# A change to a kernel

A Trainium2 kernel in raw Bass. Each change is traced through the code before it is run; then its result is given, and at the end why.

## The inputs

From the reference program:

~~~python
kernel_name = 'mk_audio_tower_d2_tok_audfeat768_r4_2b9d48'
~~~

The reference program's inputs, by name, type and shape:

~~~text
x: float32 [64, 256, 192]
L0_tok_w: float32 [192, 192]
L0_attn_time_decay: float32 [192]
L0_attn_time_first: float32 [192]
L0_attn_time_mix_k: float32 [1, 1, 192]
L0_attn_time_mix_v: float32 [1, 1, 192]
L0_attn_time_mix_r: float32 [1, 1, 192]
L0_attn_Wk: float32 [192, 192]
L0_attn_Wv: float32 [192, 192]
L0_attn_Wr: float32 [192, 192]
L0_attn_Wo: float32 [192, 192]
L0_ffn_in_weight: float32 [768, 192]
L0_ffn_in_bias: float32 [768]
L0_ffn_out_weight: float32 [768, 192]
L1_attn_Wq: float32 [192, 192]
L1_attn_Wk: float32 [192, 192]
L1_attn_bk: float32 [192]
L1_attn_Wv: float32 [192, 192]
L1_attn_bv: float32 [192]
L1_attn_gq: float32 [192]
L1_attn_gk: float32 [192]
L1_attn_Wo: float32 [192, 192]
L1_attn_bo: float32 [192]
L1_ffn_router_w: float32 [8, 192]
L1_ffn_w1: float32 [8, 192, 768]
L1_ffn_b1: float32 [8, 768]
L1_ffn_w2: float32 [8, 768, 192]
L1_ffn_b2: float32 [8, 192]
~~~

## The kernel

This version passes the check below. Parts that the changes do not touch are left out, as marked.

~~~python
from contextlib import ExitStack
import concourse.bass as bass
from concourse import mybir
ALU = mybir.AluOpType
ACT = mybir.ActivationFunctionType
AX = mybir.AxisListType
F32 = mybir.dt.float32
F32R = mybir.dt.float32r
BF16 = mybir.dt.bfloat16
U32 = mybir.dt.uint32
I32 = mybir.dt.int32
P = 128
# ... lines 13 to 15 left out
class Chain:
    def __init__(self, engine, sem, per_round):
        self.engine, self.sem, self.per_round = engine, sem, per_round
    def begin(self, r, n=0):
        self.base, self.n = r * self.per_round, n
    def link(self, ins, alone=None):
        self.n += 1
        ins.then_inc(self.sem, 1)
        self.engine.wait_ge(self.sem, self.base + self.n)
        if alone:
            alone(self.engine)
    def end(self):
        assert self.n == self.per_round, (self.n, self.per_round)
def build_tower(nc, a, out):
    NB, T2, C = a["x"].shape
    T = T2 // 2
    F = a["L0_ffn_upT"].shape[1]
    E = a["L1_ffn_routerT"].shape[1]
# ... lines 34 to 36 left out
    NG = NB // G
    N = G * T
    SEG, M = G + G // 2, N + N // 2
    SIDES = ((slice(0, G), slice(0, N)), (slice(G, SEG), slice(N, M)))
    FM = F // P
    HJ, HC = 4, HEADS // 4
    ET = 512
    ES = ET // P
    REGION = NB * T + ET
    NF, EH = NB * T * 2 // ET, ET // 2
    NT = NF + E - 1
    MAXT = NB * T // ET
    EARLY = 4
    NFU, NU = NF - EARLY, NT - EARLY
    HB, LB = 2, 4
    CH = 128
    INFO = 8
    ROW = INFO + C + CL
# ... lines 55 to 59 left out
    b1_columns = nc.dram_tensor("b1_columns", (E * P, FM), F32).ap()
    with ExitStack() as ctx:
# ... lines 62 to 66 left out
        tile_exp = sb("tile_exp", [1, NT], I32)
# ... lines 68 to 71 left out
        def sg(name, shape, dt=F32):
            return towers.enter_context(nc.sbuf_tensor(name, shape, dt))
# ... lines 74 to 128 left out
        before = sg("before", [P, P], BF16)
# ... lines 130 to 189 left out
        most_off = sg("most_off", [1, EARLY])
        taken = sg("taken", [P, 2, E])
        n_seen = sg("n_seen", [P, E])
        begun = sg("begun", [P, 2, NU])
# ... lines 194 to 196 left out
        mth_i = sg("mth_i", [P, E, MAXT], I32)
        tile_i = sg("tile_i", [P, NU], I32)
        pair_i = sg("pair_i", [P, E // 2, 2], I32)
# ... lines 200 to 206 stand in the diff
        units = sg("units", [P, 2 * E])
        unit_end = sg("unit_end", [P, 2 * E])
        unit = sg("unit", [P, NU])
        place_in = sg("place_in", [P, NU])
        extra = sg("extra", [P, 1])
        extra2 = sg("extra2", [P, 1])
        nth_half = sg("nth_half", [P, E - 1])
        pair = sg("pair", [P, E])
        odd = sg("odd", [P, E])
        is_split = sg("is_split", [P, E - 1])
        is_half = sg("is_half", [P, NU])
        base_f = sg("base_f", [P, NU])
# ... lines 219 to 222 left out
        exp_f = sg("exp_f", [P, NU])
        off_f = sg("off_f", [P, NU])
        ok_f = sg("ok_f", [P, NU])
# ... lines 226 to 235 left out
        eb1 = ring(LB, "eb1", [P, FM])
        eb2 = ring(LB, "eb2", [P, C])
        etoken = ring(LB, "etoken", [P, ES], U32)
        eweight = ring(LB, "eweight", [P, ES])
        first_is = ring(LB, "first_is", [P, ES])
        ex = ring(LB, "ex", [P, ES, ROW])
# ... lines 242 to 247 left out
        names = """tok_in weights_in passed gaps_zeroed ident_ready pool_consts dve_consts
# ... lines 249 to 258 left out
            logits_psum picked_ready base_ready tokens_ready place_psum gap_ready egap_ready slots_ready scattered
            counts_psum pad_tile_ready pads_ready pads_stored first_ready counted table_ready
            b1_in b1_psum b1_ready b1_stored
            w_high w_low w2_split e_xT_psum x_high x_low e_up_psum e_hid e_hid_low e_down_psum
            e_picked e_y e_added
            d_wkv d_tok d_b d_c d_r d_qk d_v d_route d_init d_table d_exp d_w2
            p_a p_b p_c p_r p_qk p_count p_tok p_init""".split()
        S = {n: ctx.enter_context(nc.semaphore(n)) for n in names}
        e_w1 = [ctx.enter_context(nc.semaphore(f"e_w1_{b}")) for b in range(HB)]
        e_w2 = [ctx.enter_context(nc.semaphore(f"e_w2_{b}")) for b in range(HB)]
        e_bias = [ctx.enter_context(nc.semaphore(f"e_bias{b}")) for b in range(LB)]
        N_LOADS, SP_LOADS = 42, 33
        W1_LOADS, BIAS_LOADS = 3, 2
        e_rows_in = [ctx.enter_context(nc.semaphore(f"e_rows_in{b}")) for b in range(LB)]
        block = ctx.enter_context(nc.Block())
        def stand_alone(engine):
            engine.sem_inc(S["passed"], 1)
        def queries_bank(t):
            return ps[:, 7 if t == 0 else 3, 0:HC * P]
        def stages(i):
            if isinstance(i, int):
                return [i - n if 0 <= i - n < NG else None for n in range(-1, 5)]
            return [i - n for n in range(-1, 5)]
        def rounds(engine, round_):
            for i in range(-1, 5):
                round_(i)
            with engine.Fori(5, NG - 1) as i:
                round_(i)
            for i in range(NG - 1, NG + 4):
                round_(i)
        def expert_steps(engine, step, first):
            for j in range(first, LB):
                step((j // LB, j % LB))
            whole = (NF - 2) // LB
            with engine.Fori(1, whole) as i:
                for u in range(LB):
                    step((i, u))
            for j in range(whole * LB, NT + 1):
                step((j // LB, j % LB))
        def shift(t, d):
            i, u = t
            i, u = i + (u + d) // LB, (u + d) % LB
            if isinstance(i, int) and not 0 <= LB * i + u < NT:
                return None
            return (i, u)
# ... lines 304 to 310 stand in the diff
            return isinstance(i, int) and i == NG + 2
        def early(j):
            return (j // LB, j % LB)
        def rows_bank(t):
            return 2 if at_least(t, 1) else 0
        def subtiles(t):
            return ES if not isinstance(t[0], int) or number(t) < NF else ES // 2
        def rows_of(t):
            return subtiles(t) * P
        def added(t, d):
            j = number(t) + d + 1
            if not isinstance(t[0], int):
# ... lines 323 to 333 left out
        def _(sp):
# ... lines 335 to 361 left out
            bv = row(a["L1_attn_bv"]).to_broadcast([P, C])
            later += [(b_raw[:, 0:C // 2], bv[:, 0:C // 2]),
                      (b_raw[:, C // 2:C // 2 + C], row(a["L1_attn_bk"]).to_broadcast([P, C])),
# ... lines 365 to 376 left out
            def load_x(g):
                sp.wait_ge(S["a_stats"], g)
                sp.dma_start(xt[:, :, :], x_view[:, bass.ds(g * G, G), :]).then_inc(S["x_loaded"], 16)
            total_view = total.rearrange("(b p) c -> p b c", p=T)
            def store_h(g):
                sp.wait_ge(S["hF_ready"], G * (g + 1))
                sp.dma_start(total_view[:, bass.ds(g * G, G), :], resC[:, :, :]).then_inc(S["h_stored"], 16)
            def keep_h(g):
                sp.wait_ge(S["a_stats"], g + 1)
                if not isinstance(g, int) or g > 0:
# ... lines 387 to 394 left out
            with sp.Fori(3, NG - 1) as i:
# ... lines 396 to 398 left out
            keep_h(NG - 1)
            store_h(NG - 4)
            store_h(NG - 3)
            store_h(NG - 2)
# ... lines 403 to 406 left out
            for e in range(E):
                at = sp.value_load(pad_row[0:1, e:e + 1], min_val=e * REGION, max_val=(e + 1) * REGION - 2 * ET)
                for half in range(2):
                    sp.dma_start(rows_in[bass.ds(at + half * ET, ET), :].rearrange("(p s) c -> p s c", s=ES),
                                 pad_tile).then_inc(S["pads_stored"], 16)
            def load_rows(t):
                j, u = number(t), t[1]
                if at_least(t, LB):
                    sp.wait_ge(S["e_picked"], j - LB + 1)
                    sp.wait_ge(S["e_xT_psum"], j - LB + 1)
                at = sp.value_load(tile_row[0:1, bass.ds(j, 1)], min_val=0, max_val=E * REGION)
# ... lines 418 to 440 stand in the diff
            def e_step(t):
                if shift(t, 0):
                    load_rows(t)
                    load_weights(t)
            sp.wait_ge(S["first_ready"], 1)
            sp.wait_ge(S["b1_stored"], 16)
            load_weights(early(0))
            sp.wait_ge(S["scattered"], 16 * 2 * G * (NG - 1))
            load_rows(early(0))
            load_rows(early(1))
# ... lines 451 to 457 stand in the diff
            sp.wait_ge(S["scattered"], 16 * 2 * G * NG)
            sp.wait_ge(S["table_ready"], 1)
            expert_steps(sp, e_step, EARLY)
            sp.wait_ge(S["e_added"], added((0, NT - 1), 0))
        @block.tensor
        def _(pe):
# ... lines 464 to 471 left out
            def tokens_out(bank, xT, w):
# ... lines 473 to 475 left out
                def x(n, t, k):
                    at = k * N + (2 * n + t) * T
                    return xT[:, at:at + T]
# ... lines 479 to 503 left out
            def tokens_paired(bank, xT, w):
# ... lines 505 to 507 left out
                for n, t in tiles:
                    at = (2 * n + t) * T
                    nc.tensor.matmul(o(n, t), xT[:, at:at + T], w[:, 0, :], start=(t == 0), stop=False)
                for n, t in tiles:
                    at = N + t * T
# ... lines 513 to 661 left out
            def c_values(g, t, gb):
# ... lines 663 to 667 left out
                for pairs in (range(0, 4), range(4, HEADS // 2)):
                    for odd in range(2):
                        for n in pairs:
                            rows = 32 * (n % 4)
                            last = nc.tensor.matmul(ps[rows:rows + 32, 2, n // 4 * P:(n // 4 + 1) * P],
                                                    vpad[:, t % 2, n, 32 * odd:32 * odd + 32],
                                                    probs[:, t % 2, 2 * n + odd, :],
                                                    start=(odd == 0), stop=(odd == 1))
# ... lines 676 to 694 left out
            def r_places(g):
                pe.wait_ge(S["picked_ready"], g + 1)
                if not isinstance(g, int) or g > 0:
                    pe.wait_ge(S["base_ready"], g)
                def all_of(ap, n):
                    return ap.rearrange("p (o e) -> p o e", o=1).to_broadcast([P, n, E])
# ... lines 701 to 707 left out
            def e_transposes(t):
                j, u = number(t), t[1]
                pe.wait_ge(e_rows_in[u], (t[0] + 1) * 16)
                if at_least(t, 1):
                    pe.wait_ge(S["x_low"], j)
                    pe.wait_ge(S["e_hid"], FM * (j - 1) + 4)
                for s in range(subtiles(t)):
                    for k in range(2):
                        last = nc.tensor.transpose(ps[:, rows_bank(t) + k, s * P:(s + 1) * P],
                                                   ex[u][:, s, INFO + k * CH:INFO + (k + 1) * CH], ident[:, :])
                last.then_inc(S["e_xT_psum"], 1)
# ... lines 719 to 726 stand in the diff
                    if m >= 4:
                        pe.wait_ge(S["e_hid"], FM * j + m - 3)
                    if m == 3 and not at_least(t, 1):
                        pe.wait_ge(S["hF_ready"], G * NG)
# ... lines 731 to 736 left out
                    last.then_inc(S["e_up_psum"], 1)
            def e_down(t):
# ... lines 739 to 745 stand in the diff
                    pe.wait_ge(S["counted"], 1)
                for s in range(subtiles(t)):
                    q = slice(s * P, (s + 1) * P)
                    for m in range(FM):
# ... lines 750 to 754 left out
            def round_(i):
# ... lines 756 to 763 left out
                if last_round(i): e_transposes(early(0))
# ... lines 765 to 775 left out
                if last_round(i): e_up(early(0))
                if gr is not None: r_transposes(gr, gc)
                if last_round(i): e_transposes(early(1))
# ... lines 779 to 783 left out
                if last_round(i): e_up(early(1))
# ... lines 785 to 807 left out
            pe.wait_ge(S["slots_ready"], NG)
            counts(NG)
            e_down(early(0))
            def e_step(t):
# ... lines 812 to 819 left out
        def _(act):
# ... lines 821 to 935 left out
            def e_weights(t):
                b = t[1] % HB
                act.wait_ge(e_w1[b], uses(t) * 16 * W1_LOADS)
                if at_least(t, HB):
                    act.wait_ge(S["e_up_psum"], FM * (number(t) - HB + 1))
                nc.scalar.activation(w1_hi[b][:, :, :], w1_raw[b][:, :, :], ACT.Copy).then_inc(S["w_high"], 1)
            def e_rows(t):
                b = t[1] % HB
                act.wait_ge(S["e_xT_psum"], number(t) + 1)
                if at_least(t, HB):
                    act.wait_ge(S["e_up_psum"], FM * (number(t) - HB + 1))
                nc.scalar.activation(x_hl[b][:, :, 0:rows_of(t)], ps[:, rows_bank(t):rows_bank(t) + 2, 0:rows_of(t)],
                                     ACT.Copy).then_inc(S["x_high"], 1)
            def e_gelu(t, ms=range(FM)):
                j, u, b, n = number(t), t[1], t[1] % HB, rows_of(t)
                for m in ms:
                    act.wait_ge(S["e_up_psum"], FM * j + m + 1)
                    if m == 0:
                        act.wait_ge(e_bias[u], (t[0] + 1) * 16 * BIAS_LOADS)
# ... lines 955 to 959 left out
                    nc.scalar.activation(h_hi[b][:, m, 0:n], ps[:, m % 4, 0:n], ACT.Gelu,
                                         bias=eb1[u][:, m:m + 1]).then_inc(S["e_hid"], 1)
            def round_(i):
                gn, ga, gb, gc, gr, gs = stages(i)
# ... lines 964 to 978 left out
                if last_round(i): e_weights(early(0))
# ... lines 980 to 986 left out
                if last_round(i): e_weights(early(1))
# ... lines 988 to 991 left out
                if last_round(i): e_rows(early(0))
# ... lines 993 to 1005 left out
                if last_round(i): e_gelu(early(0), (0, 1))
                if gr is not None: r_out(gr)
                if last_round(i): e_gelu(early(0), (2, 3))
                if gr is not None: transposed(gr, "r", hTC, 4)
                if last_round(i): e_rows(early(1))
                if last_round(i): e_gelu(early(0), (4, 5))
# ... lines 1012 to 1024 left out
                *chunked(w_router, a["L1_ffn_routerT"]),
            ]
            for dst, src in loads:
# ... lines 1028 to 1034 stand in the diff
                if shift(t, 2):
                    e_weights(shift(t, 2))
                if shift(t, 1):
                    e_gelu(shift(t, 1))
                if shift(t, 2):
                    e_rows(shift(t, 2))
            expert_steps(act, e_step, 1)
        @block.gpsimd
        def _(pool):
            init = Chain(pool, S["p_init"], 13)
            init.begin(0)
# ... lines 1046 to 1059 left out
            init.link(nc.gpsimd.iota(mth_i[:, :, :], [[0, E], [ET, MAXT]], base=0, channel_multiplier=0))
            init.link(nc.gpsimd.iota(tile_i[:, :], [[1, NU]], base=0, channel_multiplier=0))
            init.link(nc.gpsimd.iota(pair_i[:, :, :], [[1, E // 2], [0, 2]], base=NFU, channel_multiplier=0))
            init.link(nc.gpsimd.iota(odd_i[:, :, :], [[0, E // 2], [EH, 2]], base=0, channel_multiplier=0))
            init.end()
            pool.sem_inc(S["pool_consts"], 1)
            count = Chain(pool, S["p_count"], 2)
            tokens = Chain(pool, S["p_tok"], 2)
            def rstd(g, name, out_, shift_, mv, n):
                chain = Chain(pool, S[f"p_{name}"], 2)
                chain.begin(g)
# ... lines 1071 to 1075 left out
                chain.end()
# ... lines 1077 to 1080 left out
            def r_count(g):
                if isinstance(g, int) and g == 0:
                    pool.wait_ge(S["dve_consts"], 1)
                count.begin(g)
# ... lines 1085 to 1088 left out
                count.end()
                nc.gpsimd.tensor_tensor(run_bf[:, :], run_bf[:, :], pair_sum[:, 0, :],
                                        ALU.add).then_inc(S["base_ready"], 1)
            def r_tokens(g):
                tokens.begin(g)
                if isinstance(g, int) and g == 0:
                    pool.wait_ge(S["weights_in"], 16 * N_LOADS)
                    pool.wait_ge(S["dve_consts"], 1)
                if not isinstance(g, int) or g > 0:
# ... lines 1098 to 1100 left out
                tokens.link(nc.gpsimd.tensor_scalar(token_f[:, :], token_f[:, :], float(N), None, ALU.add))
                tokens.end()
            def r_scatter(g):
                pool.wait_ge(S["slots_ready"], g + 1)
                pool.wait_ge(S["r_twice"], g + 1)
                if isinstance(g, int) and g == NG - 1:
                    pool.wait_ge(S["pads_stored"], 16 * (2 * E + 1))
                stand_alone(pool)
                for s in range(2):
                    for t in range(G):
                        n = s * G + t
                        nc.gpsimd.indirect_dma_start(
                            rows_in, bass.IndirectOffsetOnAxis(ap=slot_i[:, n:n + 1], axis=0),
# ... lines 1114 to 1120 stand in the diff
                                        ALU.subtract).then_inc(S["w_low"], 1)
            def e_add(t):
                j, u, b = number(t), t[1], t[1] % HB
                pool.wait_ge(S["e_y"], j + 1)
                if at_least(t, 1):
                    pool.wait_ge(S["e_added"], added(t, -1))
                stand_alone(pool)
                for s in range(subtiles(t)):
                    nc.gpsimd.indirect_dma_start(
                        total, bass.IndirectOffsetOnAxis(ap=etoken[u][:, s:s + 1], axis=0),
                        ey[b][:, s, :], None, bounds_check=NB * T - 1, oob_is_err=False,
                        compute_op=ALU.add).then_inc(S["e_added"], 16)
            def round_(i):
                _, ga, _, gc, gr, gs = stages(i)
                if gc is not None: rstd(gc, "b", rstdB[:, :], shiftB[:, :], mvB, G)
                if gs is not None: rstd(gs, "r", rstdR[:, :], shiftR[:, :], mvR, G)
# ... lines 1137 to 1143 stand in the diff
                if last_round(i): e_weights(early(0))
                if last_round(i): e_weights(early(1))
            rounds(pool, round_)
            def e_step(t):
                if shift(t, 2):
                    e_weights(shift(t, 2))
                if shift(t, -1):
                    e_add(shift(t, -1))
            pool.wait_ge(S["h_stored"], 16 * NG)
            expert_steps(pool, e_step, 1)
        @block.vector
        def _(dve):
            init = Chain(dve, S["d_init"], 9)
            def zeros():
                init.begin(0)
# ... lines 1159 to 1172 left out
            def constants():
                dve.wait_ge(S["weights_in"], 16 * N_LOADS)
                dve.wait_ge(S["pool_consts"], 1)
                for k, (segs, _) in enumerate(SIDES):
                    nc.vector.tensor_copy(decay[:, segs, :], chan[:, 0, k:k + 1].rearrange("p (s t) -> p s t", t=1)
                                          .to_broadcast([P, segs.stop - segs.start, T]))
                nc.vector.scalar_tensor_tensor(gamma[:, :], gam[:, 0, :], float(HD) ** -0.5, gam[:, 1, :],
# ... lines 1180 to 1196 left out
                init.link(nc.vector.tensor_tensor(b_qkv[:, :], b_raw[:, :], b_less[:, 2:3].to_broadcast([P, 2 * C]),
# ... lines 1198 to 1347 left out
            def c_values(g, t):
                vch.begin(g, t)
                dve.wait_ge(S["exp_ready"], 2 * (G * g + t + 1))
                vch.link(nc.vector.reciprocal(rsums[:, t, :], psums[:, t, :]))
                nc.vector.tensor_tensor(
# ... lines 1353 to 1355 left out
                    .to_broadcast([P, HEADS // 2, 2, HD]),
                    ALU.mult).then_inc(S["vpad_ready"], 1)
                if t == G - 1:
                    vch.end()
            def c_attn_add(g, t):
# ... lines 1361 to 1369 left out
                if t == G - 1:
                    dve.wait_ge(S["hF_ready"], G * g + G)
                    chain.begin(g)
# ... lines 1373 to 1376 left out
                    chain.end()
            def pad_fill():
                table.begin(0)
                link = table.link
                dve.wait_ge(S["a_stats"], NG)
# ... lines 1382 to 1388 left out
            def first_tiles():
# ... lines 1390 to 1393 left out
                nc.vector.tensor_copy(expert_of[:, 0:3], most[:, 0:1].to_broadcast([P, 3]))
                nc.vector.tensor_copy(expert_of[:, 3:4], most[:, 1:2])
                nc.vector.tensor_scalar(most_off[:, 0:3], tile_i[0:1, 0:3], float(ET), None, ALU.mult)
                nc.vector.memset(most_off[:, 3:4], 0.0)
                nc.vector.tensor_tensor(taken[:, 0, :], lane8[:, 0, :], most[:, 0:1].to_broadcast([P, E]), ALU.is_equal)
# ... lines 1399 to 1407 stand in the diff
                link = route.link
                route.begin(g)
# ... lines 1410 to 1419 left out
                if not isinstance(g, int) or g > 0:
                    dve.wait_ge(S["scattered"], 16 * 2 * G * g)
                link(nc.vector.tensor_copy(rowR[:, :, 2:4], top_i[:, :, 0:2]))
                for s in range(2):
                    last = nc.vector.tensor_tensor(
                        hot[:, s, :, :], lane8[:, :, :],
                        rowR[:, :, 2 + s:3 + s].to_broadcast([P, G, E]), ALU.is_equal)
                link(last)
                if not isinstance(g, int) or g > 0:
# ... lines 1429 to 1431 left out
            def r_place(g):
                link = route.link
                route.begin(g, 4)
# ... lines 1435 to 1445 left out
                nc.vector.tensor_copy(slot_i[:, :], slot_f[:, :]).then_inc(S["slots_ready"], 1)
                route.end()
                if isinstance(g, int) and g == NG - 2:
                    pad_rows()
                    first_tiles()
            exp_chain = Chain(dve, S["d_exp"], 4)
# ... lines 1452 to 1458 stand in the diff
                w2_chain.link(nc.vector.tensor_copy(w2_hl[b][:, :, 0:C], w2_raw[b][:, :, :]))
                w2_chain.end()
                nc.vector.tensor_tensor(w2_hl[b][:, :, C:2 * C], w2_raw[b][:, :, :], w2_hl[b][:, :, 0:C].bitcast(F32),
                                        ALU.subtract).then_inc(S["w2_split"], 1)
            def e_low(t, ms=range(FM)):
                j, b, n = number(t), t[1] % HB, rows_of(t)
                for m in ms:
                    dve.wait_ge(S["e_hid"], FM * j + m + 1)
                    nc.vector.tensor_tensor(h_lo[b][:, m, 0:n], h_full[:, m, 0:n], h_hi[b][:, m, 0:n].bitcast(F32),
                                            ALU.subtract).then_inc(S["e_hid_low"], 1)
            def e_rows(t):
                b, n = t[1] % HB, rows_of(t)
                dve.wait_ge(S["x_high"], number(t) + 1)
                nc.vector.tensor_tensor(x_lo[b][:, 0:n], ps[:, rows_bank(t), 0:n], x_hl[b][:, 0, 0:n].bitcast(F32), ALU.subtract)
                nc.vector.tensor_tensor(x_hl[b][CL:P, 1, 0:n], ps[CL:P, rows_bank(t) + 1, 0:n], x_hl[b][CL:P, 1, 0:n].bitcast(F32),
                                        ALU.subtract).then_inc(S["x_low"], 1)
            def e_pick(t):
                j, u, n = number(t), t[1], subtiles(t)
                exp_chain.begin(j)
                dve.wait_ge(e_rows_in[u], (t[0] + 1) * 16)
                if at_least(t, LB):
                    dve.wait_ge(S["e_added"], added(t, -LB))
                exp_chain.link(nc.vector.tensor_tensor(first_is[u][:, 0:n], ex[u][:, 0:n, 2],
                                                       expert_of[:, bass.ds(j, 1)].to_broadcast([P, n]),
                                                       ALU.is_equal))
                nc.vector.tensor_tensor(etoken[u][:, 0:n], ex[u][:, 0:n, 4], no_token[:, 0:n], ALU.add)
                exp_chain.link(nc.vector.tensor_tensor(first_is[u][:, 0:n], first_is[u][:, 0:n], ex[u][:, 0:n, 0],
                                                       ALU.mult))
                nc.vector.tensor_tensor(eweight[u][:, 0:n], first_is[u][:, 0:n], ex[u][:, 0:n, 1],
                                        ALU.add).then_inc(S["e_picked"], 1)
            def e_result(t):
                u, b, n = t[1], t[1] % HB, subtiles(t)
                dve.wait_ge(S["e_down_psum"], number(t) + 1)
                dve.wait_ge(e_bias[u], (t[0] + 1) * 16 * BIAS_LOADS)
                if at_least(t, HB):
                    dve.wait_ge(S["e_added"], added(t, -HB))
                dve.wait_ge(S["e_picked"], number(t) + 1)
                exp_chain.link(nc.vector.tensor_tensor(
                    ey[b][:, 0:n, :], ps[:, 4:4 + n, 0:C],
                    eb2[u][:, :].rearrange("p (o c) -> p o c", o=1).to_broadcast([P, n, C]), ALU.add))
                exp_chain.link(nc.vector.tensor_tensor(ey[b][:, 0:n, :], ps[:, 4:4 + n, C:2 * C], ey[b][:, 0:n, :],
                                                       ALU.add))
                exp_chain.end()
                nc.vector.tensor_tensor(ey[b][:, 0:n, :], ey[b][:, 0:n, :],
                                        eweight[u][:, 0:n].rearrange("p (s o) -> p s o", o=1)
                                        .to_broadcast([P, n, C]), ALU.mult).then_inc(S["e_y"], 1)
            def round_(i):
                gn, ga, gb, gc, gr, gs = stages(i)
# ... lines 1507 to 1509 left out
                if isinstance(gs, int) and gs == NG - 1:
                    e_low(early(0), (0, 1, 2, 3))
                    e_rows(early(1))
                if gs is not None: r_pick(gs)
                if isinstance(gs, int) and gs == NG - 1:
                    e_low(early(0), (4, 5))
                    e_weights(early(1))
                if gb is not None: a_reciprocal(gb, 3)
                if gs is not None: r_place(gs)
                if ga is not None: a_tokens(ga)
                if gr is not None: c_keys(gr, 0)
                if gr is not None: c_keys(gr, 1)
# ... lines 1522 to 1534 left out
                if isinstance(ga, int) and ga == 0: up_halves()
# ... lines 1536 to 1539 left out
                if last_round(i): e_weights(early(0))
# ... lines 1541 to 1550 left out
                if last_round(i): e_rows(early(0))
# ... lines 1552 to 1555 left out
                if ga is not None: a_denominator(ga)
            rounds(dve, round_)
            link = table.link
# ... lines 1559 to 1575 stand in the diff
                                         ALU.is_gt))
            nc.vector.tensor_reduce(units[:, 0:E], over_half[:, :, :], AX.X, ALU.add)
            link(nc.vector.tensor_reduce(n_tiles[:, :], over[:, :, :], AX.X, ALU.add))
            link(nc.vector.tensor_tensor(units[:, E:2 * E], n_tiles[:, :], units[:, 0:E], ALU.subtract))
            link(nc.vector.tensor_tensor_scan(unit_end[:, :], one_row[:, :], units[:, :], 0.0, ALU.mult, ALU.add))
            link(nc.vector.tensor_scalar(extra[:, :], unit_end[:, E - 1:E], float(-NFU), 0.0, ALU.add, ALU.max))
            link(nc.vector.tensor_scalar(extra2[:, :], extra[:, :], 2.0, None, ALU.mult))
            late = slice(NFU, NU)
            link(nc.vector.tensor_tensor(is_split[:, :], nth_half[:, :], extra2[:, :].to_broadcast([P, E - 1]),
                                         ALU.is_lt))
            link(nc.vector.tensor_tensor(unit[:, late], unit[:, late], extra[:, :].to_broadcast([P, E - 1]),
                                         ALU.subtract))
            link(nc.vector.tensor_tensor(pair[:, 0:E - 1], pair[:, 0:E - 1], unit[:, late], ALU.subtract))
# ... lines 1589 to 1594 stand in the diff
            link(nc.vector.tensor_tensor(passed[:, :, :], passed[:, :, :], per(units[:, :], 1, [P, NU, 2 * E]),
                                         ALU.mult))
            link(nc.vector.tensor_reduce(off_f[:, :], passed[:, :, :], AX.X, ALU.add))
            link(nc.vector.tensor_scalar(is_half[:, :], exp_f[:, :], float(E), float(E), ALU.is_ge, ALU.mult))
            nc.vector.tensor_tensor(off_f[:, :], unit[:, :], off_f[:, :], ALU.subtract)
            link(nc.vector.tensor_tensor(exp_f[:, :], exp_f[:, :], is_half[:, :], ALU.subtract))
            link(nc.vector.tensor_tensor(its[:, :, :], per(exp_f[:, :], 0, [P, NU, E]),
                                         per(lane8[:, 0, :], 1, [P, NU, E]), ALU.is_equal))
            link(nc.vector.tensor_tensor(its[:, :, :], its[:, :, :], per(units[:, 0:E], 1, [P, NU, E]), ALU.mult))
            link(nc.vector.tensor_reduce(base_f[:, :], its[:, :, :], AX.X, ALU.add))
            link(nc.vector.scalar_tensor_tensor(base_f[:, :], base_f[:, :], float(ET) / E, is_half[:, :],
                                                ALU.mult, ALU.mult))
            nc.vector.tensor_scalar(ok_f[:, :], exp_f[:, :], float(E), None, ALU.is_lt)
            link(nc.vector.scalar_tensor_tensor(off_f[:, :], off_f[:, :], float(ET), place_in[:, :],
# ... lines 1609 to 1612 left out
            nc.vector.tensor_scalar(expert_of[:, EARLY:NT], exp_f[:, :], float(E - 1), None, ALU.min)
            link(nc.vector.scalar_tensor_tensor(off_f[:, :], exp_f[:, :], float(REGION), off_f[:, :],
                                                ALU.mult, ALU.add))
            nc.vector.tensor_copy(tile_exp[:, EARLY:NT], expert_of[0:1, EARLY:NT])
            link(nc.vector.tensor_tensor(off_f[:, :], off_f[:, :], base_f[:, :], ALU.add))
            for n in range(2):
                link(nc.vector.tensor_tensor(off_f[:, :], off_f[:, :], begun[:, n, :], ALU.add))
# ... lines 1620 to 1633 stand in the diff
                    e_result(t)
            expert_steps(dve, e_step, 1)
def kernel(**inputs):
    import numpy as _np
    import concourse.bacc as _bacc
    from concourse import mybir as _mybir
    from concourse.bass_utils import run_bass_kernel_spmd as _run
    nc = _bacc.Bacc("TRN2", target_bir_lowering=False, num_devices=1)
# ... lines 1642 to 1644 left out
    laid = {
# ... lines 1646 to 1663 left out
        "L1_ffn_b2": w["L1_ffn_b2"],
# ... lines 1665 to 1670 left out
    B, T2, C = w["x"].shape
# ... lines 1672 to 1674 left out
~~~

## The check

Each version is built for the chip and then run in the instruction-level simulator with its race detector on. The run must end, and the outputs must be finite and agree with the reference within bounds. A version can fail by a data race, a semaphore race, a deadlock, NaN or inf, wrong values, a read of memory that it has not written, or a refusal by the build. The simulator fills memory that was never written with NaN and refuses most reads of bytes that still belong to an earlier tile.

## Change 1, to the kernel above

~~~diff
--- before.py
+++ after.py
@@ -200,7 +200,8 @@
         odd_i = sg("odd_i", [P, E // 2, 2], I32)
         spare = probs[:, :, :, :].rearrange("p a h q -> p (a h q)")
         at = [0, E * MAXT, 2 * E * MAXT, 3 * E * MAXT, 3 * E * MAXT + NU * 2 * E, 3 * E * MAXT + NU * 3 * E]
-        mth, over, over_half = (spare[:, at[n]:at[n + 1]].rearrange("p (e m) -> p e m", m=MAXT) for n in range(3))
+        over, over_half = (spare[:, at[n]:at[n + 1]].rearrange("p (e m) -> p e m", m=MAXT) for n in range(1, 3))
+        mth = sg("mth", [P, E, MAXT])
         passed = spare[:, at[3]:at[4]].rearrange("p (n e) -> p n e", e=2 * E)
         its = spare[:, at[4]:at[5]].rearrange("p (n e) -> p n e", e=E)
         n_less = sg("n_less", [P, E])
@@ -304,7 +305,13 @@
         def number(t):
             return LB * t[0] + t[1]
         def uses(t):
-            return (LB // HB) * t[0] + t[1] // HB + 1
+            kept = 1 if t[1] % HB == 0 and at_least(t, HB) else 0
+            return (LB // HB) * t[0] + t[1] // HB + 1 - kept
+        def kept(t):
+            return isinstance(t[0], int) and number(t) == HB
+        def splits(t, d=0):
+            n = number(t) + d
+            return n if not isinstance(t[0], int) or n >= HB else n + 1
         def at_least(t, n):
             return not isinstance(t[0], int) or number(t) >= n
         def last_round(i):
@@ -418,23 +425,30 @@
                 sp.dma_start(ex[u][:, 0:subtiles(t), :],
                              rows_in[bass.ds(at, rows_of(t)), :].rearrange("(p s) c -> p s c", s=subtiles(t)))\
                     .then_inc(e_rows_in[u], 16)
+            def expert(t):
+                return sp.value_load(tile_exp[0:1, bass.ds(number(t), 1)], min_val=0, max_val=E - 1)
+            def biases_of(t, e):
+                u = t[1]
+                if at_least(t, LB):
+                    sp.wait_ge(S["e_y"], number(t) - LB + 1)
+                sp.dma_start(eb1[u][:, :], b1_columns[bass.ds(e * P, P), :]).then_inc(e_bias[u], 16)
+                sp.dma_start(eb2[u][:, :], a["L1_ffn_b2"][bass.ds(e, 1), :].to_broadcast([P, C]))\
+                    .then_inc(e_bias[u], 16)
+            def load_biases(t):
+                biases_of(t, expert(t))
             def load_weights(t):
-                j, u, b = number(t), t[1], t[1] % HB
-                e = sp.value_load(tile_exp[0:1, bass.ds(j, 1)], min_val=0, max_val=E - 1)
+                j, b = number(t), t[1] % HB
+                e = expert(t)
                 w1 = a["L1_ffn_w1"]
                 if at_least(t, HB):
-                    sp.wait_ge(S["w_low"], j - HB + 1)
+                    sp.wait_ge(S["w_low"], splits(t, -HB))
                 sp.dma_start(w1_raw[b][:, 0, :], w1[bass.ds(e * C, CH), :]).then_inc(e_w1[b], 16)
                 for half in range(2):
                     sp.dma_start(w1_raw[b][half * CL:(half + 1) * CL, 1, :],
                                  w1[bass.ds(e * C + CH, CL), :]).then_inc(e_w1[b], 16)
-                if at_least(t, LB):
-                    sp.wait_ge(S["e_y"], j - LB + 1)
-                sp.dma_start(eb1[u][:, :], b1_columns[bass.ds(e * P, P), :]).then_inc(e_bias[u], 16)
-                sp.dma_start(eb2[u][:, :], a["L1_ffn_b2"][bass.ds(e, 1), :].to_broadcast([P, C]))\
-                    .then_inc(e_bias[u], 16)
+                biases_of(t, e)
                 if at_least(t, HB):
-                    sp.wait_ge(S["w2_split"], j - HB + 1)
+                    sp.wait_ge(S["w2_split"], splits(t, -HB))
                 sp.dma_start(w2_raw[b][:, :, :],
                              a["L1_ffn_w2"][bass.ds(e * F, F), :].rearrange("(m p) n -> p m n", p=P))\
                     .then_inc(e_w2[b], 16)
@@ -451,7 +465,7 @@
             load_weights(early(1))
             load_rows(early(2))
             load_rows(early(3))
-            load_weights(early(2))
+            load_biases(early(2))
             store_h(NG - 1)
             load_weights(early(3))
             sp.wait_ge(S["pads_stored"], 16 * (2 * E + 1))
@@ -719,8 +733,8 @@
             def e_up(t):
                 j, b, n_rows = number(t), t[1] % HB, rows_of(t)
                 pe.wait_ge(S["x_low"], j + 1)
-                pe.wait_ge(S["w_high"], j + 1)
-                pe.wait_ge(S["w_low"], j + 1)
+                pe.wait_ge(S["w_high"], splits(t))
+                pe.wait_ge(S["w_low"], splits(t))
                 if at_least(t, 1):
                     pe.wait_ge(S["e_hid"], FM * j)
                 for m in range(FM):
@@ -739,7 +753,7 @@
                 j, b = number(t), t[1] % HB
                 pe.wait_ge(S["e_hid"], FM * j + FM)
                 pe.wait_ge(S["e_hid_low"], FM * j + FM)
-                pe.wait_ge(S["w2_split"], j + 1)
+                pe.wait_ge(S["w2_split"], splits(t))
                 if at_least(t, 1):
                     pe.wait_ge(S["e_y"], j)
                 else:
@@ -1028,7 +1042,6 @@
                 act.dma_start(dst, src).then_inc(S["weights_in"], 16)
             assert len(loads) == N_LOADS - SP_LOADS, len(loads)
             rounds(act, round_)
-            e_weights(early(2))
             e_gelu(early(1))
             e_rows(early(2))
             def e_step(t):
@@ -1114,7 +1127,7 @@
                             rowR[:, t, :], None).then_inc(S["scattered"], 16)
             def e_weights(t):
                 b = t[1] % HB
-                pool.wait_ge(S["w_high"], number(t) + 1)
+                pool.wait_ge(S["w_high"], splits(t))
                 if at_least(t, HB):
                     pool.wait_ge(S["e_up_psum"], FM * (number(t) - HB + 1))
                 nc.gpsimd.tensor_tensor(w1_lo[b][:, :, :], w1_raw[b][:, :, :], w1_hi[b][:, :, :].bitcast(F32),
@@ -1137,7 +1150,6 @@
                 if gs is not None: r_tokens(gs)
                 if gr is not None: rstd(gr, "qk", rstd_qk[:, :], shift_qk[:, :], mv_qk, 2 * G)
                 if ga is not None: rstd(ga, "a", rstdA[:, :], shiftA[:, :], mvA, G)
-                if isinstance(gs, int) and gs == NG - 1: e_weights(early(2))
                 if gs is not None: r_count(gs)
                 if gc is not None: rstd(gc, "c", rstdC[:, :], shiftC[:, :], mvC, G)
                 if gs is not None: r_scatter(gs)
@@ -1399,9 +1411,15 @@
                 link(nc.vector.tensor_tensor(taken[:, 1, :], lane8[:, 0, :], most[:, 1:2].to_broadcast([P, E]),
                                              ALU.is_equal))
                 link(nc.vector.scalar_tensor_tensor(taken[:, 0, :], taken[:, 0, :], 3.0, taken[:, 1, :], ALU.mult, ALU.add))
+                nc.vector.tensor_copy(unit[:, :], tile_i[:, :])
+                nc.vector.tensor_copy(pair[:, :], pair_i[:, :, :].rearrange("p a b -> p (a b)"))
+                nc.vector.tensor_copy(odd[:, :], odd_i[:, :, :].rearrange("p a b -> p (a b)"))
+                nc.vector.memset(place_in[:, :], 0.0)
                 nc.vector.tensor_copy(tile_exp[:, 0:EARLY], expert_of[0:1, 0:EARLY])
                 nc.vector.scalar_tensor_tensor(tile_row[:, 0:EARLY], expert_of[0:1, 0:EARLY], float(REGION), most_off[:, :],
                                                ALU.mult, ALU.add).then_inc(S["first_ready"], 1)
+                nc.vector.tensor_copy(mth[:, :, :], mth_i[:, :, :])
+                nc.vector.tensor_scalar(nth_half[:, :], unit[:, NFU:NU], float(-NFU), None, ALU.add)
             def r_pick(g):
                 if isinstance(g, int) and g == NG - 2:
                     pad_fill()
@@ -1452,7 +1470,7 @@
             w2_chain = Chain(dve, S["d_w2"], 1)
             def e_weights(t):
                 b = t[1] % HB
-                w2_chain.begin(number(t))
+                w2_chain.begin(splits(t) - 1)
                 dve.wait_ge(e_w2[b], uses(t) * 16)
                 if at_least(t, HB):
                     dve.wait_ge(S["e_down_psum"], number(t) - HB + 1)
@@ -1559,17 +1577,11 @@
             dve.wait_ge(S["counts_psum"], 2)
             nc.vector.tensor_copy(n_tok[:, :], ps[:, 7, 0:E]).then_inc(S["counted"], 1)
             e_rows(early(2))
-            e_low(early(1))
-            nc.vector.tensor_copy(mth[:, :, :], mth_i[:, :, :])
-            nc.vector.tensor_copy(unit[:, :], tile_i[:, :])
-            nc.vector.tensor_copy(pair[:, :], pair_i[:, :, :].rearrange("p a b -> p (a b)"))
-            nc.vector.tensor_copy(odd[:, :], odd_i[:, :, :].rearrange("p a b -> p (a b)"))
-            nc.vector.memset(place_in[:, :], 0.0)
+            e_low(early(1), (0, 1, 2))
             dve.wait_ge(S["counted"], 1)
             link(nc.vector.scalar_tensor_tensor(n_tok[:, :], taken[:, 0, :], float(-ET), n_tok[:, :], ALU.mult, ALU.add))
             def per(ap, n, shape):
                 return ap.rearrange("p (o e) -> p o e" if n else "p (e o) -> p e o", o=1).to_broadcast(shape)
-            nc.vector.tensor_scalar(nth_half[:, :], unit[:, NFU:NU], float(-NFU), None, ALU.add)
             link(nc.vector.tensor_scalar(n_less[:, :], n_tok[:, :], float(-EH), None, ALU.add))
             nc.vector.tensor_tensor(over[:, :, :], per(n_tok[:, :], 0, [P, E, MAXT]), mth[:, :, :], ALU.is_gt)
             link(nc.vector.tensor_tensor(over_half[:, :, :], per(n_less[:, :], 0, [P, E, MAXT]), mth[:, :, :],
@@ -1589,6 +1601,9 @@
             link(nc.vector.tensor_tensor(pair[:, 0:E - 1], pair[:, 0:E - 1], is_split[:, :], ALU.mult))
             nc.vector.tensor_tensor(place_in[:, late], odd[:, 0:E - 1], is_split[:, :], ALU.mult)
             link(nc.vector.tensor_tensor(unit[:, late], unit[:, late], pair[:, 0:E - 1], ALU.add))
+            e_low(early(1), (3, 4, 5))
+            e_pick(early(0))
+            e_result(early(0))
             link(nc.vector.tensor_tensor(passed[:, :, :], per(unit[:, :], 0, [P, NU, 2 * E]),
                                          per(unit_end[:, :], 1, [P, NU, 2 * E]), ALU.is_ge))
             link(nc.vector.tensor_reduce(exp_f[:, :], passed[:, :, :], AX.X, ALU.add))
@@ -1620,14 +1635,12 @@
             link(nc.vector.tensor_copy(tile_row[:, EARLY:NT], off_f[0:1, :]))
             dve.sem_inc(S["table_ready"], 1)
             table.end()
-            e_pick(early(0))
-            e_result(early(0))
             def e_step(t):
                 if shift(t, 1):
                     e_low(shift(t, 1))
                 if shift(t, 2):
                     e_rows(shift(t, 2))
-                if shift(t, 1):
+                if shift(t, 1) and not kept(shift(t, 1)):
                     e_weights(shift(t, 1))
                 if shift(t, 0):
                     e_pick(t)
~~~

### Trace

1. Hunks in order.
- `mth` leaves `spare` (a view of `probs`) and becomes its own tensor `[P, E, MAXT]`; `over` and `over_half` keep ranges 1 and 2.
- `uses` subtracts `kept`; new `kept(t)` and `splits(t, d)`.
- SP: `expert`, `biases_of`, `load_biases`; `load_weights` waits use `splits(t, -HB)`; tile 2 loads biases only.
- PE: `e_up` and `e_down` wait on `splits(t)`.
- ACT and Pool: `e_weights(early(2))` removed; Pool waits `w_high` at `splits(t)`.
- DVE `first_tiles`: copies into `unit`, `pair`, `odd`, memset `place_in`, then `mth` and `nth_half`.
- DVE `e_weights`: `w2_chain.begin(splits(t) - 1)`.
- DVE tail: `e_low(early(1))` in two parts, `e_pick` and `e_result` of tile 0 moved inside the table, tile 2's `e_weights` skipped.

2. May tile 2 use tile 0's weights? `expert_of[:, 0:3]` takes `most[:, 0:1]`, so tiles 0, 1 and 2 have one expert. With `HB = 2`, tile 2 uses slot 0, loaded for tile 0. Tile 3 takes slot 1 and `most[:, 1:2]`. The data are right.

3. Do the load counts agree? `uses`: tile 0 gives 1, tile 1 gives 1, tile 2 gives 0+1+1-1 = 1, tile 3 gives 2, tile 4 gives 2+0+1-1 = 2, tile 5 gives 3, tile 6 gives 2+1+1-1 = 3. Slot 0 is loaded by tiles 0, 4, 6, so ACT waits `e_w1[0]` at 48, 96, 144, and DVE waits `e_w2[0]` at 16, 32, 48. Inside the Fori, `at_least` is true and even `u` subtracts one, which agrees with the concrete values.

4. Do the split counts agree? `splits`: tile 0 is 1, tile 1 is 2, tile 2 is 2, tile 3 is 3, tile 4 is 4; in the Fori it is the tile number. `splits(t, -HB)`: tile 3 has n = 1, so 2; tile 4 has n = 2, so 2; tile 5 is 3; tile 6 is 4. Tile 3's raw slot 1 is refilled after tile 1's split (value 2), and tile 4's raw slot 0 after value 2, past tile 0's split. `w2_chain` begins at 0, 1, 2, 3 for tiles 0, 1, 3, 4, one increment each, so its wait values are exact.

5. Could slot 0's split weights be overwritten before tile 2 has used them? ACT and Pool for tile 4 wait `e_up_psum` at `FM * 3`, which covers tiles 0 to 2. DVE for tile 4 waits `e_down_psum` at 3. Tile 2's matmuls have finished by then.

6. Are all three splits of tile 2 dropped, and nothing else? ACT's and Pool's `expert_steps(..., 1)` begin with `shift(t, 2)` = tile 3. DVE's first step has `shift(t, 1)` = tile 2, which `kept` skips. Next is tile 3. Biases for tile 2 add 32 to `e_bias[2]`, which the gelu and the result await. `tile_exp[0:4]` is written before `first_ready` as before.

7. Can the moved `e_result(early(0))` block the table? It waits `e_down_psum` at 1. PE issues `counts(NG)` and then `e_down(early(0))`, which needs `e_hid` 6, `e_hid_low` 6, `w2_split` 1 and `counted` 1. `counted` is raised earlier in the DVE stream, and `e_low(early(0), ...)` and `e_weights(early(0))` lie inside the rounds. PE does not wait for `table_ready`. `e_low(early(1), (3, 4, 5))` waits for `e_hid` up to 12 from `e_gelu(early(1))`, which ACT reaches right after its rounds; its left-out waits cannot be read. The printed lines show no cycle. `exp_chain` and `table` use different semaphores, so interleaving them keeps each count.

8. Is the early write of `mth` safe against `probs`? It would have clashed with attention still running at NG-2, but the tensor now has its own bytes. `over`, `over_half`, `passed` and `its` are written only after the rounds, as before. Sources `mth_i`, `tile_i`, `pair_i`, `odd_i` come from Pool; `init.end()` precedes `pool_consts`, which `constants()` awaits. The growth is `E * MAXT * 4` bytes per partition; no total can be formed from the printed lines.

9. Are the new DVE instructions ordered among themselves? After the last `link` in `first_tiles` the stream is:
- `nc.vector.tensor_copy(unit[:, :], tile_i[:, :])`, no increment
- copies of `pair` and `odd`, memset of `place_in`, copy of `tile_exp`
- the `tile_row` instruction, `.then_inc(S["first_ready"], 1)`, which DVE does not wait for
- copy of `mth`
- `nc.vector.tensor_scalar(nth_half[:, :], unit[:, NFU:NU], ...)`

The last one reads `unit[:, NFU:NU]`, bytes written by the first. Does any wait stand between? None is printed: the `taken` link ends before the write, and `first_ready` is awaited by SP. The Trainium skill's Vector page says that DRAIN does not make a same-engine read after write safe, and treats a semaphore as what such a dependency needs. It also reports that one intervening op removed the staleness measured on the chip, so the finite values would likely be right; but that is a measurement of timing, not an ordering that a semaphore proves.

10. Did the old text order this pair? Yes. `unit` was copied, then `link(...n_tok...)` raised the table semaphore and DVE waited on it; only after that came `nth_half`. An in-order later completion covered the `unit` copy. The move removed precisely that wait. Other dependencies here are guarded: `expert_of` is read after two links, `most_off` after the same links, and `n_tok` behind a wait on `counted`.

11. Other reads of the moved tensors: `mth`, `pair`, `odd`, `place_in`, `unit` and `nth_half` are read in the tail after many linked DVE waits. The link count of `table` is unchanged, since no new instruction uses `link`, so `table.end()` still agrees.

12. Weighing: the weight reuse, counters and moved result close. The unguarded `unit` write and `nth_half` read are on every schedule with no semaphore between them, and a race detector that asks for a wait on same-engine dependencies should report it. The doubt is whether the six instructions between them satisfy it. The forecast is a data race on `unit`.

Verdict before the run: it fails with a data race (chance of passing: 14 in 100).

### Result

The version failed with a data race.

~~~text
RaceCondition: Single-core race (core 0)
READ(unit) without proper synchronization with prior op WRITE(unit) which is DVE instruction #2002, but this READ is only synchronized with DVE instructions through #2001.
Prior Instruction I-10552 : DVE TensorCopy wait:S[d_table]>=7 out=[dt.float32@unit_set:[[35, 128], [1, 35]]] in=[dt.int32@tile_i_set:[[35, 128], [1, 35]]] 
Current Instruction I-10559 : DVE TensorScalarPtr out=[dt.float32@nth_half_set:[[7, 128], [1, 7]]] in=[dt.float32@unit_set+28:[[35, 128], [1, 7]], -28] op0=AluOpType.add reverse0=False op1=AluOpType.bypass reverse1=False apply_transpose=False is_tensor_scalar_addr=False is_scalar_tensor_tensor=False is_tensor_tensor_scan=False negate_second_output=False 
~~~

## Trying a fix

Steps 9 and 10 found it: `I-10552`, DVE #2002, copies `tile_i` into `unit`; `I-10559` reads `unit[:, NFU:NU]` synchronized only through #2001. The repair must supply those numbers without this dependency; `tile_i` holds them and is already awaited.

~~~diff
--- before.py
+++ after.py
@@ -1420,5 +1420,5 @@
                                                ALU.mult, ALU.add).then_inc(S["first_ready"], 1)
                 nc.vector.tensor_copy(mth[:, :, :], mth_i[:, :, :])
-                nc.vector.tensor_scalar(nth_half[:, :], unit[:, NFU:NU], float(-NFU), None, ALU.add)
+                nc.vector.tensor_scalar(nth_half[:, :], tile_i[:, NFU:NU], float(-NFU), None, ALU.add)
             def r_pick(g):
                 if isinstance(g, int) and g == NG - 2:
~~~

`nth_half` now depends only on `tile_i`, written by Pool before `pool_consts`, which DVE awaited. `most_off` already takes an int32 `tile_i` slice through `tensor_scalar`, so the conversion has a precedent and small integers stay exact. No semaphore count or space total changes. Its tail reader stays behind many table links. The remaining risk is a second fault that the race hid in the shared weight slot or the moved `e_result`; the printed counts close. Chance of passing: 84 in 100.

The patched version passed the check.

The run confirms that reading `tile_i[:, NFU:NU]` ends the reported race and that no second fault shows in the simulator; the patched version was not run on a chip. The patch cures the fault and gives up no part of the change. The call of `constants()`, whose wait orders the reads of `tile_i`, stands in left-out lines; the passing run bears that ordering out. The cause's "must supply those numbers without this dependency" is too strong: `nth_half` could also return to the tail after the `n_tok` link.

## Why change 1 failed

A DVE read of bytes that DVE wrote needs, between the two, an explicit drain or a wait that covers the write, by its own increment or by one ordered after it, and program order does not supply it. The rule comes from the message, and the Trainium skill's Vector page agrees. Before the change, the increment and wait of `link(...)` on `n_tok` covered the copy. Given that page's measurement of one intervening op, a chip would likely read correct values here; not run there.

The trace in hindsight. The forecast was right, and by the real cause. Step 9 decided it with the right pair, step 10 named the lost wait, and step 12 gave the correct count of six instructions between.

The failing result settles step 12's doubt: intervening instructions do not satisfy the detector. The patched version then passed with the weight reuse of steps 2 to 6 and the moved `e_result` of step 7 in place, so neither the left-out `e_gelu` waits nor the space for `mth` in step 8 stopped it. The counts of steps 3 and 4 agree when recounted; no run tested those hunks alone.

To carry over. When DVE lines are moved out of a linked chain, check each pair of a write and a later read of the same bytes in which either has moved, for an explicit drain between them or a wait that covers the write. Other instructions in between do not count for the race detector, and reading the original source can remove the dependency.
